# A change to a kernel

A Trainium2 kernel in raw Bass. Each change is traced through the code before it is run; then its result is given, and at the end why.

## The inputs

From the reference program:

~~~python
kernel_name = 'mk_flamingo_gated_d4_seqx_r8_5a6b1c'
~~~

The reference program's inputs, by name, type and shape:

~~~text
x: float32 [8, 56, 256]
ctx_2048: float32 [8, 1500, 256]
mask_BxS2_ik0: int32 [8, 1500]
mask_BxS2_bf1: bool [8, 1500]
g_xattn: float32 [4]
g_ffn: float32 [4]
L0_xattn_Wq: float32 [256, 256]
L0_xattn_bq: float32 [256]
L0_xattn_Wk: float32 [256, 256]
L0_xattn_bk: float32 [256]
L0_xattn_Wv: float32 [256, 256]
L0_xattn_bv: float32 [256]
L0_xattn_Wo: float32 [256, 256]
L0_xattn_bo: float32 [256]
L0_xattn_ln_gamma: float32 [256]
L0_xattn_ln_beta: float32 [256]
L0_xattn_residual_scale: float32 []
L0_ffn_w_gate_router: float32 [8, 256]
L0_ffn_w_gate_proj: float32 [8, 96, 256]
L0_ffn_w_up_proj: float32 [8, 96, 256]
L0_ffn_w_down_proj: float32 [8, 256, 96]
L1_xattn_Wq: float32 [256, 256]
L1_xattn_Wk: float32 [256, 64]
L1_xattn_Wv: float32 [256, 64]
L1_xattn_Wo: float32 [256, 256]
L1_ffn_gate_w: float32 [32, 256]
L1_ffn_Wg: float32 [32, 96, 256]
L1_ffn_Wu: float32 [32, 96, 256]
L1_ffn_Wd: float32 [32, 256, 96]
L2_xattn_Wq: float32 [256, 256]
L2_xattn_Wg: float32 [256, 256]
L2_xattn_bg: float32 [256]
L2_xattn_Wkv: float32 [512, 256]
L2_xattn_Wo: float32 [256, 256]
L2_ffn_W_router: float32 [256, 8]
L2_ffn_We_gate: float32 [8, 256, 176]
L2_ffn_We_up: float32 [8, 256, 176]
L2_ffn_We_down: float32 [8, 176, 256]
L2_ffn_Ws_gate: float32 [256, 352]
L2_ffn_Ws_up: float32 [256, 352]
L2_ffn_Ws_down: float32 [352, 256]
L3_xattn_Wq: float32 [256, 256]
L3_xattn_bq: float32 [256]
L3_xattn_Wkv: float32 [256, 512]
L3_xattn_bkv: float32 [512]
L3_xattn_Wp: float32 [256, 256]
L3_xattn_bp: float32 [256]
L3_ffn_wa: float32 [256, 16]
L3_ffn_rg: float32 [16, 256, 128]
L3_ffn_rgb: float32 [16, 128]
L3_ffn_rw1: float32 [16, 256, 128]
L3_ffn_rb1: float32 [16, 128]
L3_ffn_rw2: float32 [16, 128, 256]
L3_ffn_rb2: float32 [16, 256]
L3_ffn_sg: float32 [2, 256, 128]
L3_ffn_sgb: float32 [2, 128]
L3_ffn_sw1: float32 [2, 256, 128]
L3_ffn_sb1: float32 [2, 128]
L3_ffn_sw2: float32 [2, 128, 256]
L3_ffn_sb2: float32 [2, 256]
~~~

## The kernel

This version passes the check below. Parts that the changes do not touch are left out, as marked.

~~~python
import math
import numpy as np
import concourse.bass as bass
from concourse import mybir
from contextlib import ExitStack
FP32 = mybir.dt.float32
BF16 = mybir.dt.bfloat16
U32 = mybir.dt.uint32
I32 = mybir.dt.int32
U8 = mybir.dt.uint8
ALU = mybir.AluOpType
ACT = mybir.ActivationFunctionType
X_AXIS = mybir.AxisListType.X
XY_AXES = mybir.AxisListType.XY
B, S, D = 8, 56, 256
N_TOK = B * S
TT, NT = 112, 4
T = 1500
KP, KN = 125, 12
KC = 500
H, HD = 16, 16
# ... lines 22 to 26 left out
class Stage:
    def __init__(self, nc, name):
        self.nc, self.name, self.stack, self.semaphores = nc, name, ExitStack(), []
    def sb(self, name, shape, dt=FP32):
        return self.stack.enter_context(self.nc.sbuf_tensor(f"{self.name}_{name}", shape, dt))
    def ps(self, name, shape, dt=FP32):
        return self.stack.enter_context(self.nc.psum_tensor(f"{self.name}_{name}_ps", shape, dt))
    def sem(self, name):
        self.semaphores.append(self.stack.enter_context(self.nc.semaphore(f"{self.name}_{name}")))
        return self.semaphores[-1]
    def sems(self, name, n):
        return [self.sem(f"{name}{k}") for k in range(n)]
    def start_at_one(self, *semaphores):
        flat = list(semaphores)
        while any(isinstance(x, list) for x in flat):
            flat = [y for x in flat for y in (x if isinstance(x, list) else [x])]
        for k, x in enumerate(flat):
            (self.nc.sync, self.nc.gpsimd, self.nc.scalar, self.nc.vector)[k % 4].sem_inc(x, 1)
# ... lines 45 to 59 left out
def in_order(engine, sem, start=0):
    count = [start]
    def link(instruction):
        count[0] += 1
        instruction.then_inc(sem, 1)
        engine.wait_ge(sem, count[0])
        return count[0]
# ... lines 67 to 70 left out
        loaded, gates_raw_ready = st.sem("loaded"), st.sem("gates_raw_ready")
# ... lines 72 to 92 left out
def norm_stage(P, k):
    nc = P.nc
    with Stage(nc, f"norm{k}") as st:
# ... lines 96 to 101 left out
        dve_step, var_ready, std_ready = st.sem("dve_step"), st.sem("var_ready"), st.sem("std_ready")
# ... lines 103 to 132 left out
def ffn_stage(P, k, E, n, F, routing, weight_e, biased=False):
    nc, dram = P.nc, P.dram
    with Stage(nc, f"ffn{k}") as st:
# ... lines 136 to 166 left out
        router_done, dve_step, logits_ready = st.sem("router_done"), st.sem("dve_step"), st.sem("logits_ready")
# ... lines 168 to 221 left out
        def _(act):
# ... lines 223 to 230 left out
            with act.Fori(0, n // 2) as i:
                for s in range(2):
                    act.wait_ge(gate_done[s], i + 1)
                    act.wait_ge(h_ready[s], i + 1)
                    if biased:
                        nc.scalar.activation(act_g[:, s, :], gate_ps[s][0:F, 0:N_TOK], ACT.Gelu,
                                             bias=b_gate[:, s]).then_inc(act_ready[s], 1)
# ... lines 238 to 330 left out
def xattn0_stage(P):
    nc, dram = P.nc, P.dram
    HH = 8
    with Stage(nc, "xa0") as st:
# ... lines 335 to 339 left out
        zeros = st.sb("zeros", [KP, HH * S])
        escale, ebias = ([st.sb(f"{n}{s}", [KP, KN]) for s in range(2)] for n in ("escale", "ebias"))
        qT = st.sb("qT", [128, 2, N_TOK])
        oT = st.sb("oT", [128, 2, N_TOK])
# ... lines 344 to 351 left out
        num, den, rden, unit = (st.sb(n, [128, S]) for n in ("num", "den", "rden", "unit"))
# ... lines 353 to 359 left out
        loaded, ctx_loaded = st.sem("loaded"), st.sems("ctx_loaded", 2)
# ... lines 361 to 364 left out
        exp_done, pv_done, acc_done = st.sems("exp_done", 3), st.sems("pv_done", 3), st.sems("acc_done", 3)
        den_done, taken = st.sem("den_done"), st.sems("taken", 2)
        dve_step, scale_ready = st.sem("dve_step"), st.sems("scale_ready", 2)
# ... lines 368 to 372 left out
        PER = 9
# ... lines 374 to 388 left out
        def _(pe):
# ... lines 390 to 396 left out
            with pe.Fori(0, B // 2) as i:
                for s in range(2):
# ... lines 399 to 414 left out
                    def weigh(m):
                        h, n = m // KN, m % KN
                        pe.wait_ge(exp_done[m % 3], RU * b + m // 3 + 2)
                        if n == 0:
                            pe.wait_ge(taken[h], b + 1)
                            pe.wait_ge(proj_free[0], PER * b + PER + 1)
                            pe.wait_ge(proj_free[1], PER * b + PER + 1)
                        nc.tensor.matmul(pv_ps[h][:, 0:HH * S], v[s][:, n, h * 128:(h + 1) * 128], probs[m % 3][:],
                                         start=(n == 0), stop=(n == KN - 1)).then_inc(pv_done[m % 3], 1)
# ... lines 424 to 478 left out
        def _(act):
# ... lines 480 to 483 left out
            with act.Fori(0, B // 2) as i:
                for s in range(2):
                    b = 2 * i + s
                    act.wait_ge(att_done[s], i + 1)
                    for u in range(6):
                        h, c3 = u // 3, u % 3
                        act.wait_ge(proj_done[u % 2], PER * b + u // 2 + 1)
                        nc.scalar.activation(kT[s][:, h, c3 * KC:(c3 + 1) * KC], proj_ps[u % 2][:, 0:KC], ACT.Identity,
                                             bias=bk[:, h:h + 1]).then_inc(proj_free[u % 2], 1)
                    for m in range(M):
# ... lines 494 to 499 left out
                        nc.scalar.activation(probs[m % 3][:], clipped[m % 3][:], ACT.Exp, bias=ebias[s][:, at:at + 1],
                                             scale=escale[s][:, at:at + 1]).then_inc(exp_done[m % 3], 1)
# ... lines 502 to 504 left out
        def _(dve):
# ... lines 506 to 509 left out
            with dve.Fori(0, B // 2) as i:
                for s in range(2):
# ... lines 512 to 520 left out
                    def take(h):
                        E0 = 9 * (2 * b + h)
                        steps = [0]
                        def done(ins):
                            steps[0] += 1
                            ins.then_inc(dve_step, 1)
                            dve.wait_ge(dve_step, 2 + E0 + steps[0])
# ... lines 528 to 568 left out
def xattn1_stage(P):
    nc, dram = P.nc, P.dram
    G, HG, GD = 4, 4, 64
    R, NR = 128, 7
    KA = GD + 3
    with Stage(nc, "xa1") as st:
# ... lines 575 to 578 left out
        oT = st.sb("oT", [GD, HG, N_TOK])
# ... lines 580 to 582 left out
        qA = [st.sb(f"qA{s}", [KA, G, HG, S]) for s in range(2)]
# ... lines 584 to 586 left out
        negmax, den, rden = st.sb("negmax", [R, NR]), st.sb("den", [R, NR]), st.sb("rden", [R, NR])
# ... lines 588 to 592 left out
        loaded, ctx_loaded, keep_loaded = st.sem("loaded"), st.sems("ctx_loaded", 2), st.sems("keep_loaded", 2)
        q_done, q_ready = st.sem("q_done"), st.sem("q_ready")
        proj_done, proj_free = st.sem("proj_done"), st.sem("proj_free")
        qA_ready, mask_ready, pv_done = st.sems("qA_ready", 2), st.sems("mask_ready", 2), st.sems("pv_done", 2)
        score_done, max_done, exp_done, norm_done = (st.sem("score_done"), st.sem("max_done"), st.sem("exp_done"),
                                                     st.sem("norm_done"))
        turn_done, turn_free = st.sems("turn_done", 2), st.sems("turn_free", 2)
        rows_done, dve_step, taken, o_done = st.sem("rows_done"), st.sem("dve_step"), st.sem("taken"), st.sem("o_done")
# ... lines 601 to 603 left out
        PER = 5
# ... lines 605 to 622 left out
        def _(pe):
# ... lines 624 to 632 left out
            with pe.Fori(0, B // 2) as i:
                for s in range(2):
# ... lines 635 to 642 left out
                    for half in range(2):
                        pe.wait_ge(proj_free, PER * b + 3 + half + 1)
                        for n in range(6):
                            t0 = (half * 6 + n) * KP
# ... lines 647 to 659 left out
                    def turn_and_weigh(r):
                        pe.wait_ge(norm_done, NR * b + r + 1)
                        for q in range(QT):
# ... lines 663 to 666 left out
                            for n in range(4):
                                t0 = (q * 4 + n) * KP
# ... lines 669 to 703 left out
        def _(act):
# ... lines 705 to 707 left out
            with act.Fori(0, B // 2) as i:
                for s in range(2):
# ... lines 710 to 723 left out
                    for r in range(NR):
                        act.wait_ge(max_done, NR * b + r + 1)
                        nc.scalar.activation(probs[r % 2][:], score_ps[:, :, 0:KC], ACT.Exp, bias=negmax[:, r:r + 1],
                                             accum_out=den[:, r:r + 1]).then_inc(exp_done, 1)
# ... lines 728 to 731 left out
        def _(dve):
# ... lines 733 to 740 left out
            with dve.Fori(0, B // 2) as i:
                for s in range(2):
# ... lines 743 to 765 left out
                    dve.wait_ge(dve_step, (NR + 1) * b + NR + 1)
# ... lines 767 to 772 left out
def xattn2_stage(P):
    nc, dram = P.nc, P.dram
    with Stage(nc, "xa2") as st:
# ... lines 776 to 780 left out
        gateT, oT = st.sb("gateT", [128, 2, N_TOK]), st.sb("oT", [128, 2, N_TOK])
        ctxT = [st.sb(f"ctxT{s}", [128, KT, T]) for s in range(2)]
        RING = 3
# ... lines 784 to 786 left out
        rden = st.sb("rden", [128, 2, S])
        kv_ps = [st.ps(f"kv{r}", [128, 512]) for r in range(RING)]
        sum_ps = [st.ps(f"sum{h}", [128, 512]) for h in range(2)]
        out_ps = st.ps("out", [128, 512])
        q_ps = [st.ps(f"q{h}", [128, 512]) for h in range(2)]
        loaded, ctx_loaded = st.sem("loaded"), st.sems("ctx_loaded", 2)
        q_done, q_low, q_exp, gate_done, gate_ready = (st.sem("q_done"), st.sem("q_low"), st.sem("q_exp"),
                                                       st.sem("gate_done"), st.sem("gate_ready"))
        kv_done, low_done, relu_done, exp_done = (st.sems(n, RING) for n in ("kv_done", "low_done", "relu_done", "exp_done"))
        fk_done, used = st.sems("fk_done", RING), st.sems("used", RING)
        v_done = st.sems("v_done", RING)
        sum_done, sum_read, out_done, out_read = st.sems("sum_done", 2), st.sem("sum_read"), st.sem("out_done"), st.sem("out_read")
        dve_step, o_done, dve_q = st.sem("dve_step"), st.sem("o_done"), st.sem("dve_q")
# ... lines 800 to 815 left out
        def _(pe):
            load_wait(pe, loaded, N_LOADS)
            for w, done in ((wq, q_done), (wg, gate_done)):
                for h in range(2):
# ... lines 820 to 824 left out
                    last.then_inc(done, 1)
# ... lines 826 to 860 left out
            pe.wait_ge(out_read, B + 1)
# ... lines 862 to 867 left out
        def _(act):
            load_wait(act, loaded, N_LOADS)
            for h in range(2):
                act.wait_ge(q_low, 2 * h + 1)
                nc.scalar.activation(eq[:, h, :], lq[:, h, :], ACT.Exp).then_inc(q_exp, 1)
            for h in range(2):
                act.wait_ge(gate_done, h + 1)
                nc.scalar.activation(gateT[:, h, :], q_ps[h][:, 0:N_TOK], ACT.Sigmoid, bias=bg[:, h:h + 1]).then_inc(gate_ready, 1)
            with act.Fori(0, B // 2) as i:
                for s in range(2):
                    b = 2 * i + s
                    for n in range(KN):
# ... lines 880 to 884 left out
                        nc.scalar.activation(ek[r][:], low[r][:], ACT.Exp).then_inc(exp_done[r], 1)
        @block.vector
        def _(dve):
# ... lines 888 to 893 left out
            for h in range(2):
                dve.wait_ge(q_exp, h + 1)
                dve.wait_ge(q_low, 4)
                nc.vector.tensor_tensor(fq[:, h, :], fq[:, h, :], eq[:, h, :], ALU.add).then_inc(dve_q, 1)
            dve.wait_ge(loaded, 16 * N_LOADS)
            with dve.Fori(0, B // 2) as i:
                for s in range(2):
                    b = 2 * i + s
                    for n in range(KN):
                        r = n % RING
                        dve.wait_ge(kv_done[r], RU * b + n // RING + 1)
                        dve.wait_ge(exp_done[r], RU * b + n // RING + 1)
# ... lines 906 to 913 left out
                        dve.wait_ge(exp_done[r], RU * b + n // RING + 2)
                        nc.vector.tensor_tensor(fk[r][:], pos[r][:], ek[r][:], ALU.add).then_inc(fk_done[r], 1)
# ... lines 916 to 923 left out
                    nc.vector.tensor_scalar(rden[:], view[:, :, 1, :], 1e-6, None, ALU.add).then_inc(dve_step, 1)
                    dve.wait_ge(dve_step, 3 * b + 1)
                    nc.vector.reciprocal(rden[:], rden[:]).then_inc(dve_step, 1)
                    dve.wait_ge(dve_step, 3 * b + 2)
                    nc.vector.tensor_tensor(rden[:], view[:, :, 0, :], rden[:], ALU.mult).then_inc(dve_step, 1)
                    dve.wait_ge(dve_step, 3 * b + 3)
# ... lines 930 to 936 left out
ROUND = 12582912.0
def xattn3_stage(P):
    nc = P.nc
    P.kT_dram = nc.dram_tensor("k_parts", (3, D, B, T), BF16).ap()
    P.qT_dram = nc.dram_tensor("q_parts", (3, D, N_TOK), BF16).ap()
    with Stage(nc, "xa3") as keep:
        values = keep.sb("values", [128, B * KN * D])
        P.v32 = values[0:KP].rearrange("p (n d) -> p n d", d=D)
        halves = values[0:KP].bitcast(BF16).rearrange("p (a n) -> p a n", a=4)
        P.v8 = values[0:KP].bitcast(BF16)[:, 0:B * KN * D].rearrange("p (n d) -> p n d", d=D)
        P.vpad = [halves[:, 2 + s, :].rearrange("p (n d) -> p n d", d=128) for s in range(2)]
        P.v_scale = keep.sb("v_scale", [128, 2])
        P.oT = keep.sb("oT", [128, 2, N_TOK])
        P.rden = keep.sb("rden", [TT, NT, H])
# ... lines 951 to 954 left out
def xattn3_keys(P):
    nc, dram = P.nc, P.dram
    KE = KP + 1
    with Stage(nc, "xa3k") as st:
        wkv, bkv = st.sb("wkv", [128, KT, 2 * D]), st.sb("bkv", [128, 2 * D])
        ident16 = st.sb("ident16", [128, 128], BF16)
# ... lines 961 to 963 left out
        scale, inv = ([st.sb(f"{n}{s}", [KP, KN, H]) for s in range(2)] for n in ("scale", "inv"))
        part = [st.sb(f"part{x}", [KP, KN, D], BF16) for x in range(3)]
        turned = [st.sb(f"turned{r}", [128, T], BF16) for r in range(2)]
        RING = 3
# ... lines 968 to 970 left out
        loaded, ctx_loaded, ident_ready = st.sem("loaded"), st.sems("ctx_loaded", 2), st.sem("ident_ready")
        kv_done, kv_read = st.sems("kv_done", RING), st.sems("kv_read", RING)
        dve_step = st.sem("dve_step")
        ints_ready, khat_done = st.sems("ints_ready", 2), st.sems("khat_done", 2)
        part_done = [st.sems(f"part{x}_done", 2) for x in range(3)]
        part_turned = [st.sems(f"part{x}_turned", 2) for x in range(3)]
        rest_done = [st.sems(f"rest{x}_done", 2) for x in range(2)]
        turn_done, copied, stored = st.sems("turn_done", 2), st.sems("copied", 2), st.sems("stored", 2)
# ... lines 979 to 1018 left out
        def _(pool):
            with pool.Fori(0, B // 2) as i:
                for s in range(2):
                    pool.wait_ge(ints_ready[s], i + 2)
                    nc.gpsimd.tensor_tensor(by_head(kb[s][:]), by_head(ints[:]), wide(scale[s][:]), ALU.mult).then_inc(khat_done[s], 1)
                for s in range(2):
                    pool.wait_ge(part_done[1][s], i + 2)
                    nc.gpsimd.tensor_tensor(kb[s][:], kb[s][:], part[1][:], ALU.subtract).then_inc(rest_done[1][s], 1)
        @block.scalar
        def _(act):
            with act.Fori(0, B // 2) as i:
                for s in range(2):
                    b = 2 * i + s
                    for x, source in enumerate((khat_done, rest_done[0], rest_done[1])):
# ... lines 1033 to 1036 left out
                        nc.scalar.activation(part[x][:], kb[s][:], ACT.Copy).then_inc(part_done[x][s], 1)
                        for h in range(2):
                            act.wait_ge(turn_done[h], 3 * b + x + 2)
                            act.wait_ge(stored[h], 16 * (3 * b + x) + 1)
                            nc.scalar.activation(turned[h][:].rearrange("p (a n t) -> p a n t", a=2, n=6),
                                                 turn_ps[h][:, :, 0:6 * KE].rearrange("p a (n t) -> p a n t", t=KE)[:, :, :, 0:KP], ACT.Copy).then_inc(copied[h], 1)
# ... lines 1043 to 1045 left out
            for h in range(2):
                act.wait_ge(stored[h], 16 * 3 * B + 1)
        @block.vector
        def _(dve):
            dve.wait_ge(loaded, 32)
            nc.vector.tensor_copy(ident16[:], P.ident[:]).then_inc(ident_ready, 1)
            with dve.Fori(0, B // 2) as i:
                for s in range(2):
# ... lines 1054 to 1062 left out
                    steps = [0]
                    def done(ins):
                        steps[0] += 1
                        ins.then_inc(dve_step, 1)
                        dve.wait_ge(dve_step, 4 * b + steps[0])
# ... lines 1068 to 1073 left out
                    nc.vector.tensor_scalar(ints[:], ints[:], ROUND, -ROUND, ALU.add, ALU.add).then_inc(ints_ready[s], 1)
                for s in range(2):
                    dve.wait_ge(part_done[0][s], i + 2)
                    nc.vector.tensor_tensor(kb[s][:], kb[s][:], part[0][:], ALU.subtract).then_inc(rest_done[0][s], 1)
def xattn3_values_queries(P):
    nc, dram = P.nc, P.dram
    with Stage(nc, "xa3q") as st:
# ... lines 1081 to 1085 left out
        scale, inv = st.sb("scale", [TT, NT, H]), st.sb("inv", [TT, NT, H])
        part = [st.sb(f"part{x}", [TT, NT, D], BF16) for x in range(3)]
        ident16 = st.sb("ident16", [128, 128], BF16)
        partT = st.sb("partT", [128, 3, 2, N_TOK], BF16)
        q_ps = st.ps("q_ps", [128, NT, D])
        vt_ps, row_ps = st.ps("vt", [128, 512]), st.ps("row", [128, 512])
        turn_ps = [st.ps(f"turn{r}", [128, 1024], BF16) for r in range(2)]
        loaded, q_done, vmax_done, vt_done = st.sem("loaded"), st.sem("q_done"), st.sem("vmax_done"), st.sem("vt_done")
        diag_done, row_done, dve_step = st.sem("diag_done"), st.sem("row_done"), st.sem("dve_step")
# ... lines 1095 to 1097 left out
        def _(sp):
            sp.dma_start(wq[:], dram["x3_wq"].rearrange("(c p) n -> p c n", p=128)).then_inc(loaded, 16)
            sp.dma_start(bq[:], dram["x3_bq"]).then_inc(loaded, 16)
            for x in range(3):
                sp.wait_ge(copied, 2 * x + 2)
                sp.dma_start(P.qT_dram[x].rearrange("(h p) t -> p h t", p=128), partT[:, x]).then_inc(stored, 16)
            sp.wait_ge(stored, 48)
        @block.tensor
        def _(pe):
# ... lines 1107 to 1113 left out
            for x in range(3):
                for h in range(2):
# ... lines 1116 to 1118 left out
                    for j in range(NT):
                        last = nc.tensor.transpose(turn_ps[k % 2][:, j * TT:(j + 1) * TT], part[x][:, j, h * 128:(h + 1) * 128],
                                                   ident16[0:TT, 0:TT])
# ... lines 1122 to 1131 left out
        def _(act):
            for k in range(6):
                act.wait_ge(turn_done, k + 1)
                nc.scalar.activation(partT[:, k // 2, k % 2, :], turn_ps[k % 2][:, 0:N_TOK], ACT.Copy).then_inc(copied, 1)
        @block.vector
        def _(dve):
            link = in_order(dve, dve_step)
            load_wait(dve, loaded, 2)
            nc.vector.tensor_copy(ident16[:], P.ident[:])
            dve.wait_ge(q_done, 1)
            link(nc.vector.tensor_tensor(q[:], q_ps[0:TT], bq[0:TT, :].unsqueeze(1).broadcast_to([TT, NT, D]), ALU.add))
            link(nc.vector.tensor_scalar(q[:], q[:], 0.25, None, ALU.mult))
            def groups(t):
                return t.rearrange("p j (h e) -> p (j h) e", e=HD)
            def wide(t):
                return t.rearrange("p j h -> p (j h)").unsqueeze(2).broadcast_to([TT, NT * H, HD])
            link(nc.vector.tensor_reduce(scale[:].rearrange("p j h -> p (j h)"), groups(q[:]), X_AXIS, ALU.max, apply_absolute_value=True))
            link(nc.vector.tensor_scalar(scale[:], scale[:], 1.0 / 127.0, 1e-8, ALU.mult, ALU.max))
            link(nc.vector.reciprocal(inv[:], scale[:]))
            link(nc.vector.tensor_tensor(groups(qi[:]), groups(q[:]), wide(inv[:]), ALU.mult))
            link(nc.vector.tensor_scalar(qi[:], qi[:], ROUND, -ROUND, ALU.add, ALU.add))
            link(nc.vector.tensor_tensor(groups(q[:]), groups(qi[:]), wide(scale[:]), ALU.mult))
            for x in range(2):
                link(nc.vector.tensor_copy(part[x][:], q[:]))
                link(nc.vector.tensor_tensor(q[:], q[:], part[x][:], ALU.subtract))
            nc.vector.tensor_copy(part[2][:], q[:]).then_inc(parts_done, 1)
            nc.vector.tensor_reduce(vmax[:], P.v32.rearrange("p n d -> p d n"), X_AXIS, ALU.max, apply_absolute_value=True)\
                .then_inc(vmax_done, 1)
            dve.wait_ge(vt_done, 1)
            link(nc.vector.tensor_reduce(P.v_scale[:], vt_ps[:, 0:2 * KP].rearrange("p (h t) -> p h t", h=2), X_AXIS, ALU.max))
            link(nc.vector.tensor_scalar(P.v_scale[:], P.v_scale[:], 1.0 / 127.0, 1e-8, ALU.mult, ALU.max))
            link(nc.vector.reciprocal(vinv[:], P.v_scale[:]))
            for h in range(2):
                last = nc.vector.tensor_scalar(vdiag[:, h, :], P.ident[:], vinv[:, h:h + 1], None, ALU.mult)
            last.then_inc(diag_done, 1)
            dve.wait_ge(row_done, 1)
            link(nc.vector.tensor_copy(vinv_row[:], row_ps[0:KP, 0:D]))
            for b in range(B):
# ... lines 1170 to 1189 stand in the diff
        negmax, esum = st.sb("negmax", [TT, NT, NC]), st.sb("esum", [TT, NT, NC])
        diff, corr = st.sb("diff", [TT, NT, NC]), st.sb("corr", [TT, NT, NC])
        negm, m_rest = st.sb("negm", [TT, NT]), st.sb("m_rest", [TT, NT])
# ... lines 1193 to 1351 stand in the diff
        wp, bp = st.sb("wp", [128, 2, D]), st.sb("bp", [128, D])
        wide = st.sb("wide", [TT, NT, D])
        delta = st.sb("delta", [TT, NT, D])
        turn_ps = [st.ps(f"turn{h}", [128, 512]) for h in range(2)]
        o_ps = st.ps("o", [128, NT, D])
        loaded, wide_done, turn_done, oT_ready, o_done = (
            st.sem(n) for n in ("loaded", "wide_done", "turn_done", "oT_ready", "o_done"))
        dve_step = st.sem("dve_step")
        block = st.block()
        @block.sync
        def _(sp):
            sp.dma_start(wp[:], dram["x3_wp"].rearrange("(c p) n -> p c n", p=128)).then_inc(loaded, 16)
            sp.dma_start(bp[:], dram["x3_bp"]).then_inc(loaded, 16)
        @block.tensor
        def _(pe):
            pe.wait_ge(wide_done, 1)
            for h in range(2):
                for j in range(NT):
                    last = nc.tensor.transpose(turn_ps[h][:, j * TT:(j + 1) * TT], wide[:, j, h * 128:(h + 1) * 128],
                                               P.ident[0:TT, 0:TT])
                last.then_inc(turn_done, 1)
            load_wait(pe, loaded, 2)
            pe.wait_ge(oT_ready, 2)
            for j in range(NT):
                for h in range(2):
                    last = nc.tensor.matmul(o_ps[0:TT, j, :], P.oT[:, h, j * TT:(j + 1) * TT], wp[:, h, :],
                                            start=(h == 0), stop=(h == 1))
            last.then_inc(o_done, 1)
        @block.vector
        def _(dve):
            link = in_order(dve, dve_step)
            nc.vector.tensor_copy(wide[:].rearrange("p j (h e) -> p (j h) e", e=HD),
                                  P.rden[:].rearrange("p j h -> p (j h)").unsqueeze(2).broadcast_to([TT, NT * H, HD])).then_inc(wide_done, 1)
            for h in range(2):
                dve.wait_ge(turn_done, h + 1)
                nc.vector.tensor_tensor(P.oT[:, h, :], P.oT[:, h, :], turn_ps[h][:, 0:N_TOK], ALU.mult).then_inc(oT_ready, 1)
            dve.wait_ge(o_done, 1)
            link(nc.vector.tensor_tensor(delta[:], o_ps[0:TT], bp[0:TT, :].unsqueeze(1).broadcast_to([TT, NT, D]), ALU.add))
            nc.vector.scalar_tensor_tensor(P.x[:], delta[:], P.gates[0:TT, 3:4], P.x[:], ALU.mult, ALU.add)
# ... lines 1391 to 1399 left out
    P = Program(nc, dram, out)
    with ExitStack() as stack:
        def sb(name, shape, dt=FP32):
            return stack.enter_context(nc.sbuf_tensor("s_" + name, shape, dt))
        P.x, P.xn = sb("x", [TT, NT, D]), sb("xn", [TT, NT, D])
        P.xnT = sb("xnT", [128, KT, N_TOK])
        P.ident, P.ones = sb("ident", [128, 128]), sb("ones", [128, 128])
        P.head_mask, P.iota = sb("head_mask", [128, 8]), sb("iota", [128, 32])
        P.gates = sb("gates", [128, 9])
# ... lines 1409 to 1426 left out
def laid_out(i):
# ... lines 1428 to 1430 left out
    def rows(a):
        return np.broadcast_to(a, (128, a.size))
    def halves(a):
        return a.reshape(2, 128).T
# ... lines 1435 to 1438 left out
    d["head_mask"] = (p[:, None] // HD == np.arange(8)[None]).astype(np.float32)
# ... lines 1440 to 1502 left out
~~~

## The check

Each version is built for the chip and then run in the instruction-level simulator with its race detector on. The run must end, and the outputs must be finite and agree with the reference within bounds. A version can fail by a data race, a semaphore race, a deadlock, NaN or inf, wrong values, a read of memory that it has not written, or a refusal by the build. The simulator fills memory that was never written with NaN and refuses most reads of bytes that still belong to an earlier tile. The race detector takes semaphore waits and drains, with what follows from them, as order. Queue order serves between TensorE's matmuls and transposes, except in the row-tile case below; on another engine it does not order a compute instruction's write after an earlier compute instruction's read, whatever the distance. It also counts as data races, when nothing orders them, two engines on one PSUM bank and 32-partition quadrant, reads included; two matmuls from different row tiles of one tiling mode into one bank and quadrant; and two Pool instructions in which different Q7 cores both read or both write the same 16 partitions, the cores being counted from each operand's start partition. A wait on an engine's compute instruction covers its earlier compute instructions. Most reads of SBUF or PSUM bytes last written under another tensor's name are refused, padding included.

## Change 1, to the kernel above

~~~diff
--- before.py
+++ after.py
@@ -1170,20 +1170,33 @@
                 link(nc.vector.tensor_tensor(vscaled[0][:], P.v32[:, b * KN:(b + 1) * KN, :],
                                              vinv_row[:].unsqueeze(1).broadcast_to([KP, KN, D]), ALU.mult))
                 link(nc.vector.tensor_scalar(P.v8[:, b * KN:(b + 1) * KN, :], vscaled[0][:], ROUND, -ROUND, ALU.add, ALU.add))
+def attend_order(span, *streams):
+    return [(name, k) for _, name, k in sorted((first + k * step, name, k) for name, count, first, step in streams for k in range(count))
+            if span is None or k < span]
 def xattn3_attend(P):
     nc, dram = P.nc, P.dram
     NK = B * KN
-    CHUNK = 3 * KC
-    NA, NC = NT * (B * T // CHUNK), B * T // CHUNK
+    CHUNK = 2 * KC
+    NC = B * T // CHUNK
+    NA = NT * NC
     NG = NK // 3
-    PER = (NA + NG) // 2
+    PER_A, PER_G = NA // 2, NG // 2
+    QUARTERS = 4
+    GQ = NG // QUARTERS
     QROWS, MROWS = 6 * HD, 3
     K_PART, Q_PART = (0, 0, 0, 1, 1, 2), (0, 1, 2, 0, 1, 0)
+    A_FIRST, A_STEP = 2.0, 27.0 / NA
+    PE_ORDER = [("first", NA, A_FIRST - 1.7, A_STEP), ("keys", NG, 2 - 0.8, 1.0), ("weigh", NG, 2 - 0.7, 1.0),
+                ("turn", 1, 30.5, 1.0)]
+    ACT_ORDER = [("first", NA, A_FIRST, A_STEP), ("exp", NG, 0.0, 1.0), ("rows", 1, 30.6, 1.0), ("corr", 1, 30.7, 1.0)]
+    DVE_ORDER = [("first", NA, A_FIRST - 0.9, A_STEP), ("round", NG, 0.9, 1.0), ("split", 1, 29.5, 1.0),
+                 ("den", 1, 31.5, 1.0)]
     with Stage(nc, "xa3a") as st:
         kS = [st.sb(f"kS{s}", [QROWS + MROWS, B * T], BF16) for s in range(2)]
-        qS = [st.sb(f"qS{s}", [QROWS + MROWS, N_TOK], BF16) for s in range(2)]
+        qA = [st.sb(f"qA{s}", [QROWS, N_TOK], BF16) for s in range(2)]
+        qB = [st.sb(f"qB{s}", [QROWS + MROWS, N_TOK], BF16) for s in range(2)]
         vpad = P.vpad
-        zeros = st.sb("zeros", [KP, N_TOK], BF16)
+        zeros, ones16 = st.sb("zeros", [KP, N_TOK], BF16), st.sb("ones16", [KP, HD], BF16)
         ident16 = st.sb("ident16", [128, 128], BF16)
         e = [st.sb(f"e{r}", [KP, 3, N_TOK]) for r in range(2)]
         r8 = [st.sb(f"r8{r}", [KP, 3, N_TOK], BF16) for r in range(2)]
@@ -1193,159 +1206,242 @@
         m_parts = st.sb("m_parts", [TT, NT, MROWS], BF16)
         den, rden_h = st.sb("den", [TT, NT]), st.sb("rden_h", [TT, NT])
         ln255 = st.sb("ln255", [128, 1])
-        ring = [st.ps(f"ring{p}", [128, 3, 512]) for p in range(2)]
-        misc_ps = st.ps("misc", [128, 1024], BF16)
+        first_ps = [st.ps(f"first{p}", [128, 2, 512]) for p in range(2)]
+        keys_ps = st.ps("keys", [128, 3, 512])
         out_ps = st.ps("out", [128, 512])
-        prep, head_loaded, head_done, vpad_ready = st.sem("prep"), st.sems("head_loaded", 2), st.sems("head_done", 2), st.sems("vpad_ready", 2)
-        mm_done, exp_done = st.sems("mm_done", 2), st.sems("exp_done", 2)
-        max_done, split_done, mT_done, m_ready = st.sem("max_done"), st.sem("split_done"), st.sem("mT_done"), st.sem("m_ready")
-        diff_done, corr_done, rden_done = st.sem("diff_done"), st.sem("corr_done"), st.sem("rden_done")
+        mT_ps = first_ps[0][QROWS:QROWS + MROWS, 0, :].bitcast(BF16)
+        prep, vpad_ready = st.sem("prep"), st.sems("vpad_ready", 2)
+        qA_loaded, qB_loaded = st.sems("qA_loaded", 2), st.sems("qB_loaded", 2)
+        k_loaded = [st.sems(f"k_loaded{s}_", QUARTERS) for s in range(2)]
+        first_scored, first_summed, max_done = st.sems("first_scored", 2), st.sems("first_summed", 2), st.sem("max_done")
+        keys_scored, keys_exp = st.sem("keys_scored"), st.sem("keys_exp")
+        split_done, mT_done, m_ready = st.sem("split_done"), st.sem("mT_done"), st.sem("m_ready")
+        diff_done, corr_done = st.sem("diff_done"), st.sem("corr_done")
         round_done, pv_done = st.sems("round_done", 2), st.sems("pv_done", 2)
         dve_step, half_done, half_read = st.sem("dve_step"), st.sem("half_done"), st.sem("half_read")
         pool_step = st.sem("pool_step")
-        st.start_at_one(head_done, exp_done, round_done, pv_done)
+        st.start_at_one(first_summed, keys_exp, round_done, pv_done)
         block = st.block()
         @block.sync
         def _(sp):
-            for half in range(2):
-                with sp.Fori(0, 4) as i:
-                    for s in range(2):
-                        sp.wait_ge(head_done[s], 4 * half + i + 1)
-                        row = (8 * half + 2 * i + s) * HD
-                        for g in range(6):
-                            sp.dma_start(qS[s][g * HD:(g + 1) * HD, :], P.qT_dram[Q_PART[g], bass.ds(row, HD), :]).then_inc(head_loaded[s], 16)
-                            sp.dma_start(kS[s][g * HD:(g + 1) * HD, :].rearrange("p (b t) -> p b t", b=B),
-                                         P.kT_dram[K_PART[g], bass.ds(row, HD), :, :]).then_inc(head_loaded[s], 16)
+            def load_queries(t, loaded, row):
+                for g in range(6):
+                    sp.dma_start(t[g * HD:(g + 1) * HD, :], P.qT_dram[Q_PART[g], bass.ds(row, HD), :]).then_inc(loaded, 16)
+            def load_keys(s, quarter, row):
+                b0, nb = quarter * B // QUARTERS, B // QUARTERS
+                for g in range(6):
+                    sp.dma_start(kS[s][g * HD:(g + 1) * HD, b0 * T:(b0 + nb) * T].rearrange("p (b t) -> p b t", b=nb),
+                                 P.kT_dram[K_PART[g], bass.ds(row, HD), b0:b0 + nb, :]).then_inc(k_loaded[s][quarter], 16)
+            for s in range(2):
+                load_queries(qA[s], qA_loaded[s], s * HD)
+                for quarter in range(QUARTERS):
+                    load_keys(s, quarter, s * HD)
+                load_queries(qB[s], qB_loaded[s], s * HD)
+            with sp.Fori(0, H // 2 - 1) as i:
+                for s in range(2):
+                    h = 2 * i + s
+                    sp.wait_ge(first_scored[1], PER_A * h + PER_A)
+                    load_queries(qA[s], qA_loaded[s], (h + 2) * HD)
+                    for quarter in range(QUARTERS):
+                        sp.wait_ge(keys_scored, NG * h + GQ * (quarter + 1))
+                        load_keys(s, quarter, (h + 2) * HD)
+                    load_queries(qB[s], qB_loaded[s], (h + 2) * HD)
         @block.gpsimd
         def _(pool):
             link = in_order(pool, pool_step)
+            ones_wide = ones16[:].unsqueeze(1).broadcast_to([KP, NK, HD])
+            link(nc.gpsimd.memset(ones16[:], 1.0))
+            for s in range(2):
+                link(nc.gpsimd.memset(kS[s][QROWS:QROWS + MROWS, :], 1.0))
+            link(nc.gpsimd.memset(zeros[:], 0.0))
+            link(nc.gpsimd.memset(ln255[:], math.log(255.0)))
             for s in range(2):
                 link(nc.gpsimd.memset(vpad[s], 0.0))
-                link(nc.gpsimd.memset(kS[s][QROWS:QROWS + MROWS, :], 1.0))
-            link(nc.gpsimd.memset(zeros[:], 0.0))
-            nc.gpsimd.memset(ln255[:], math.log(255.0)).then_inc(prep, 1)
+            nc.gpsimd.memset(negmax[:], 0.0).then_inc(prep, 1)
+            for s in range(2):
+                nc.gpsimd.tensor_tensor(vpad[s][:, :, s * HD:(s + 1) * HD], P.v8[:, :, s * HD:(s + 1) * HD], ones_wide, ALU.mult)\
+                    .then_inc(vpad_ready[s], 1)
+            with pool.Fori(0, H // 2 - 1) as i:
+                for s in range(2):
+                    h = 2 * i + s
+                    pool.wait_ge(pv_done[1], PER_G * h + PER_G + 1)
+                    nc.gpsimd.tensor_tensor(vpad[s][:, :, bass.ds(i % 4 * (2 * HD) + s * HD, HD)], P.v8[:, :, 0:HD], P.v8[:, :, 0:HD],
+                                            ALU.subtract).then_inc(pool_step, 1)
+                    pool.wait_ge(pool_step, 7 + h + 1)
+                    nc.gpsimd.tensor_tensor(vpad[s][:, :, bass.ds((i + 1) % 4 * (2 * HD) + s * HD, HD)], P.v8[:, :, bass.ds((h + 2) * HD, HD)],
+                                            ones_wide, ALU.mult).then_inc(vpad_ready[s], 1)
         @block.tensor
         def _(pe):
+            def first(h, s, hs, a):
+                p, c, j = a % 2, a // NT, a % NT
+                if a == 0:
+                    pe.wait_ge(qA_loaded[s], 96 * hs + 96)
+                if a % (NA // QUARTERS) == 0:
+                    pe.wait_ge(k_loaded[s][a // (NA // QUARTERS)], 96 * hs + 96)
+                pe.wait_ge(first_summed[p], PER_A * h + a // 2 + 1)
+                for k in range(2):
+                    t0 = c * CHUNK + k * KC
+                    last = nc.tensor.matmul(first_ps[p][0:TT, k, 0:KC], qA[s][0:QROWS, j * TT:(j + 1) * TT],
+                                            kS[s][0:QROWS, t0:t0 + KC], start=True, stop=True)
+                last.then_inc(first_scored[p], 1)
+            def turn(h):
+                pe.wait_ge(split_done, h + 1)
+                pe.wait_ge(first_summed[0], PER_A * h + PER_A + 1)
+                for j in range(NT):
+                    last = nc.tensor.transpose(mT_ps[:, j * TT:(j + 1) * TT], m_parts[:, j, :], ident16[0:TT, 0:TT])
+                last.then_inc(mT_done, 1)
+            def keys(h, s, hs, g):
+                if g == 0:
+                    pe.wait_ge(m_ready, h + 1)
+                    pe.wait_ge(qB_loaded[s], 96 * hs + 96)
+                pe.wait_ge(keys_exp, NG * h + g + 1)
+                for k in range(3):
+                    t0 = (3 * g + k) * KP
+                    last = nc.tensor.matmul(keys_ps[0:KP, k, 0:N_TOK], kS[s][:, t0:t0 + KP], qB[s][:], start=True, stop=True)
+                last.then_inc(keys_scored, 1)
+            def weigh(h, s, hs, g):
+                if g == 0:
+                    pe.wait_ge(vpad_ready[s], hs + 1)
+                pe.wait_ge(round_done[g % 2], PER_G * h + g // 2 + 2)
+                for k in range(3):
+                    last = nc.tensor.matmul(out_ps[:, 0:N_TOK], vpad[s][:, 3 * g + k, :], r8[g % 2][:, k, :],
+                                            start=False, stop=False, skip_group_check=True)
+                last.then_inc(pv_done[g % 2], 1)
+            def head(i, s, more=True):
+                h = 2 * i + s
+                following = (h + 1, 1 - s, i + s)
+                for what, k in attend_order(None, *PE_ORDER):
+                    if what == "first" and more:
+                        first(*following, k)
+                    elif what == "turn" and more:
+                        turn(h + 1)
+                    elif what == "keys" and k + 2 < NG:
+                        keys(h, s, i, k + 2)
+                    elif what == "keys" and more:
+                        keys(*following, k + 2 - NG)
+                    elif what == "weigh":
+                        weigh(h, s, i, k)
             pe.wait_ge(prep, 2)
+            for a in range(NA):
+                first(0, 0, 0, a)
+            turn(0)
+            for g in range(2):
+                keys(0, 0, 0, g)
             for half in range(2):
                 if half:
                     pe.wait_ge(half_read, 1)
                 nc.tensor.matmul(out_ps[:, 0:N_TOK], zeros[:, 0:128], zeros[:], start=True, stop=False, skip_group_check=True)
-                with pe.Fori(0, 4) as i:
+                with pe.Fori(4 * half, 4 + 3 * half) as i:
                     for s in range(2):
-                        h = 8 * half + 2 * i + s
-                        hs = 4 * half + i
-                        pe.wait_ge(head_loaded[s], 192 * hs + 192)
-                        for a in range(NA):
-                            p, j, c = a % 2, a // NC, a % NC
-                            pe.wait_ge(exp_done[p], PER * h + a // 2 + 1)
-                            for k in range(3):
-                                t0 = c * CHUNK + k * KC
-                                last = nc.tensor.matmul(ring[p][0:TT, k, 0:KC], qS[s][0:QROWS, j * TT:(j + 1) * TT],
-                                                        kS[s][0:QROWS, t0:t0 + KC], start=True, stop=True)
-                            last.then_inc(mm_done[p], 1)
-                        pe.wait_ge(split_done, h + 1)
-                        for j in range(NT):
-                            last = nc.tensor.transpose(misc_ps[QROWS:QROWS + MROWS, j * TT:(j + 1) * TT], m_parts[:, j, :],
-                                                       ident16[0:TT, 0:TT])
-                        last.then_inc(mT_done, 1)
-                        pe.wait_ge(m_ready, h + 1)
-                        def weigh(g):
-                            pe.wait_ge(round_done[g % 2], NG // 2 * h + g // 2 + 2)
-                            if g == 0:
-                                pe.wait_ge(vpad_ready[s], hs + 1)
-                            for k in range(3):
-                                last = nc.tensor.matmul(out_ps[:, 0:N_TOK], vpad[s][:, 3 * g + k, :], r8[g % 2][:, k, :],
-                                                        start=False, stop=False, skip_group_check=True)
-                            last.then_inc(pv_done[g % 2] if g < NG - 1 else head_done[s], 1)
-                        for g in range(NG):
-                            p = g % 2
-                            pe.wait_ge(exp_done[p], PER * h + NA // 2 + g // 2 + 1)
-                            for k in range(3):
-                                t0 = (3 * g + k) * KP
-                                last = nc.tensor.matmul(ring[p][0:KP, k, 0:N_TOK], kS[s][:, t0:t0 + KP], qS[s][:], start=True, stop=True)
-                            last.then_inc(mm_done[p], 1)
-                            if g >= 2:
-                                weigh(g - 2)
-                        weigh(NG - 2)
-                        weigh(NG - 1)
+                        head(i, s)
+                if half:
+                    head(H // 2 - 1, 0)
+                    head(H // 2 - 1, 1, more=False)
                 nc.tensor.matmul(out_ps[:, 0:N_TOK], zeros[:, 0:128], zeros[:], start=False, stop=True, skip_group_check=True)\
                     .then_inc(half_done, 1)
         @block.scalar
         def _(act):
+            def first(h, a):
+                p, c, j = a % 2, a // NT, a % NT
+                act.wait_ge(max_done, NA * h + a + 1)
+                nc.scalar.activation(first_ps[p][0:TT, :, 0:KC], first_ps[p][0:TT, :, 0:KC], ACT.Exp,
+                                     bias=negmax[:, j, c:c + 1], accum_out=esum[:, j, c:c + 1]).then_inc(first_summed[p], 1)
+            def rows(h, s):
+                act.wait_ge(mT_done, h + 1)
+                nc.scalar.activation(qB[s][QROWS:QROWS + MROWS, :], mT_ps[:, 0:N_TOK], ACT.Copy).then_inc(m_ready, 1)
+            def correction(h):
+                act.wait_ge(diff_done, h + 1)
+                nc.scalar.activation(corr[:], diff[:], ACT.Exp).then_inc(corr_done, 1)
+            def exponential(h, g):
+                act.wait_ge(keys_scored, NG * h + g + 1)
+                act.wait_ge(round_done[g % 2], PER_G * h + g // 2 + 1)
+                nc.scalar.activation(e[g % 2][:], keys_ps[0:KP, :, 0:N_TOK], ACT.Exp, bias=ln255[0:KP, :]).then_inc(keys_exp, 1)
+            def head(i, s, more=True):
+                h = 2 * i + s
+                for what, k in attend_order(None, *ACT_ORDER):
+                    if what == "exp":
+                        exponential(h, k)
+                    elif what == "first" and more:
+                        first(h + 1, k)
+                    elif what == "rows" and more:
+                        rows(h + 1, 1 - s)
+                    elif what == "corr" and more:
+                        correction(h + 1)
             act.wait_ge(prep, 2)
+            for a in range(NA):
+                first(0, a)
+            rows(0, 0)
+            correction(0)
             for half in range(2):
-                with act.Fori(0, 4) as i:
+                with act.Fori(4 * half, 4 + 3 * half) as i:
                     for s in range(2):
-                        h = 8 * half + 2 * i + s
-                        for a in range(NA):
-                            p, j, c = a % 2, a // NC, a % NC
-                            act.wait_ge(max_done, NA * h + a + 1)
-                            nc.scalar.activation(ring[p][0:TT, :, 0:KC], ring[p][0:TT, :, 0:KC], ACT.Exp,
-                                                 bias=negmax[:, j, c:c + 1], accum_out=esum[:, j, c:c + 1]).then_inc(exp_done[p], 1)
-                        act.wait_ge(mT_done, h + 1)
-                        nc.scalar.activation(qS[s][QROWS:QROWS + MROWS, :], misc_ps[QROWS:QROWS + MROWS, 0:N_TOK], ACT.Copy)\
-                            .then_inc(m_ready, 1)
-                        for g in range(NG):
-                            p = g % 2
-                            act.wait_ge(mm_done[p], PER * h + NA // 2 + g // 2 + 1)
-                            act.wait_ge(round_done[p], NG // 2 * h + g // 2 + 1)
-                            nc.scalar.activation(e[p][:], ring[p][0:KP, :, 0:N_TOK], ACT.Exp, bias=ln255[0:KP, :]).then_inc(exp_done[p], 1)
-                            if g == 1:
-                                act.wait_ge(diff_done, h + 1)
-                                nc.scalar.activation(corr[:], diff[:], ACT.Exp).then_inc(corr_done, 1)
-                act.wait_ge(half_done, half + 1)
-                nc.scalar.activation(P.oT[:, half, :], out_ps[:, 0:N_TOK], ACT.Copy, scale=P.v_scale[:, half:half + 1]).then_inc(half_read, 1)
+                        head(i, s)
+                if half:
+                    head(H // 2 - 1, 0)
+                    head(H // 2 - 1, 1, more=False)
         @block.vector
         def _(dve):
+            def first(h, a):
+                p, c, j = a % 2, a // NT, a % NT
+                dve.wait_ge(first_scored[p], PER_A * h + a // 2 + 1)
+                nc.vector.tensor_reduce(negmax[:, j, c:c + 1], first_ps[p][0:TT, :, 0:KC], XY_AXES, ALU.max, negate=True)\
+                    .then_inc(max_done, 1)
+            def split(h):
+                steps = [0]
+                def done(ins):
+                    steps[0] += 1
+                    ins.then_inc(dve_step, 1)
+                    dve.wait_ge(dve_step, 8 * h + steps[0])
+                dve.wait_ge(max_done, NA * h + NA)
+                done(nc.vector.tensor_reduce(negm[:], negmax[:], X_AXIS, ALU.min))
+                done(nc.vector.tensor_copy(m_parts[:, :, 0], negm[:]))
+                done(nc.vector.tensor_tensor(m_rest[:], negm[:], m_parts[:, :, 0], ALU.subtract))
+                done(nc.vector.tensor_copy(m_parts[:, :, 1], m_rest[:]))
+                done(nc.vector.tensor_tensor(m_rest[:], m_rest[:], m_parts[:, :, 1], ALU.subtract))
+                nc.vector.tensor_copy(m_parts[:, :, 2], m_rest[:]).then_inc(split_done, 1)
+                nc.vector.tensor_tensor(diff[:], negm[:].unsqueeze(2).broadcast_to([TT, NT, NC]), negmax[:], ALU.subtract)\
+                    .then_inc(diff_done, 1)
+            def denominators(h):
+                steps = [5]
+                def done(ins):
+                    steps[0] += 1
+                    ins.then_inc(dve_step, 1)
+                    dve.wait_ge(dve_step, 8 * h + steps[0])
+                dve.wait_ge(corr_done, h + 1)
+                done(nc.vector.tensor_tensor(corr[:], corr[:], esum[:], ALU.mult))
+                done(nc.vector.tensor_reduce(den[:], corr[:], X_AXIS, ALU.add))
+                done(nc.vector.reciprocal(rden_h[:], den[:]))
+                nc.vector.tensor_scalar(P.rden[:, :, bass.ds(h, 1)].rearrange("p j o -> p (j o)"), rden_h[:], 1.0 / 255.0, None, ALU.mult)
+            def rounded(h, g):
+                dve.wait_ge(keys_exp, NG * h + g + 2)
+                dve.wait_ge(pv_done[g % 2], PER_G * h + g // 2 + 1)
+                nc.vector.tensor_scalar(r8[g % 2][:], e[g % 2][:], ROUND, -ROUND, ALU.add, ALU.add).then_inc(round_done[g % 2], 1)
+            def head(i, s, more=True):
+                h = 2 * i + s
+                for what, k in attend_order(None, *DVE_ORDER):
+                    if what == "round":
+                        rounded(h, k)
+                    elif what == "first" and more:
+                        first(h + 1, k)
+                    elif what == "split" and more:
+                        split(h + 1)
+                    elif what == "den" and more:
+                        denominators(h + 1)
             nc.vector.tensor_copy(ident16[:], P.ident[:]).then_inc(prep, 1)
             dve.wait_ge(prep, 2)
+            for a in range(NA):
+                first(0, a)
+            split(0)
+            denominators(0)
             for half in range(2):
-                with dve.Fori(0, 4) as i:
+                with dve.Fori(4 * half, 4 + 3 * half) as i:
                     for s in range(2):
-                        h = 8 * half + 2 * i + s
-                        hs = 4 * half + i
-                        dve.wait_ge(head_done[s], hs + 1)
-                        steps = [0]
-                        def done(ins):
-                            steps[0] += 1
-                            ins.then_inc(dve_step, 1)
-                            dve.wait_ge(dve_step, 9 * h + steps[0])
-                        done(nc.vector.tensor_scalar(vpad[s][:, :, bass.ds((i + 3) % 4 * (2 * HD) + s * HD, HD)], P.v8[:, :, 0:HD], 0.0, None,
-                                                     ALU.mult))
-                        nc.vector.tensor_scalar(vpad[s][:, :, bass.ds((2 * i + s) * HD, HD)], P.v8[:, :, bass.ds(h * HD, HD)],
-                                                1.0, None, ALU.mult).then_inc(vpad_ready[s], 1)
-                        for a in range(NA):
-                            p, j, c = a % 2, a // NC, a % NC
-                            dve.wait_ge(mm_done[p], PER * h + a // 2 + 1)
-                            nc.vector.tensor_reduce(negmax[:, j, c:c + 1], ring[p][0:TT, :, 0:KC], XY_AXES, ALU.max, negate=True)\
-                                .then_inc(max_done, 1)
-                        dve.wait_ge(max_done, NA * h + NA)
-                        done(nc.vector.tensor_reduce(negm[:], negmax[:], X_AXIS, ALU.min))
-                        done(nc.vector.tensor_copy(m_parts[:, :, 0], negm[:]))
-                        done(nc.vector.tensor_tensor(m_rest[:], negm[:], m_parts[:, :, 0], ALU.subtract))
-                        done(nc.vector.tensor_copy(m_parts[:, :, 1], m_rest[:]))
-                        done(nc.vector.tensor_tensor(m_rest[:], m_rest[:], m_parts[:, :, 1], ALU.subtract))
-                        nc.vector.tensor_copy(m_parts[:, :, 2], m_rest[:]).then_inc(split_done, 1)
-                        nc.vector.tensor_tensor(diff[:], negm[:].unsqueeze(2).broadcast_to([TT, NT, NC]), negmax[:], ALU.subtract)\
-                            .then_inc(diff_done, 1)
-                        for g in range(NG):
-                            p = g % 2
-                            dve.wait_ge(exp_done[p], PER * h + NA // 2 + g // 2 + 2)
-                            if g // 2:
-                                dve.wait_ge(pv_done[p], (NG // 2 - p) * h + g // 2 + 1)
-                            elif p == 0:
-                                dve.wait_ge(pv_done[0], NG // 2 * h + 1)
-                            else:
-                                dve.wait_ge(head_done[1 - s], hs + s + 1)
-                            nc.vector.tensor_scalar(r8[p][:], e[p][:], ROUND, -ROUND, ALU.add, ALU.add).then_inc(round_done[p], 1)
-                            if g == 2:
-                                dve.wait_ge(corr_done, h + 1)
-                                done(nc.vector.tensor_tensor(corr[:], corr[:], esum[:], ALU.mult))
-                                done(nc.vector.tensor_reduce(den[:], corr[:], X_AXIS, ALU.add))
-                                done(nc.vector.reciprocal(rden_h[:], den[:]))
-                                nc.vector.tensor_scalar(P.rden[:, :, bass.ds(h, 1)].rearrange("p j o -> p (j o)"), rden_h[:], 1.0 / 255.0, None,
-                                                        ALU.mult)
+                        head(i, s)
+                if half:
+                    head(H // 2 - 1, 0)
+                    head(H // 2 - 1, 1, more=False)
+                dve.wait_ge(half_done, half + 1)
+                nc.vector.tensor_scalar(P.oT[:, half, :], out_ps[:, 0:N_TOK], P.v_scale[:, half:half + 1], None, ALU.mult).then_inc(half_read, 1)
 def xattn3_out(P):
     nc, dram = P.nc, P.dram
     with Stage(nc, "xa3o") as st:
~~~

### Trace

1. Hunks in order.
- `attend_order` is new. It sorts (time, name, k) tuples into a static issue order.
- Constants: CHUNK 1500→1000, NC=12, NA=48, NG=32, PER_A=24, PER_G=16, GQ=8, A_STEP=0.5625.
- SBUF: `qS` becomes `qA` and `qB`; `ones16` is added; `negmax`, `esum`, `diff` and `corr` widen with NC.
- PSUM: `first_ps` 2×2 banks, `keys_ps` 3, `out_ps` 1; `mT_ps` is a bf16 view of `first_ps[0]` at partitions 96-98, bank 0.
- Semaphores: `qA_loaded`, `qB_loaded`, `k_loaded[s][quarter]`, `first_scored`, `first_summed`, `keys_scored`, `keys_exp`; `head_done` is gone.
- SP: loads by quarter. Pool: takes over the `vpad` updates. PE, ACT and DVE: next head's first pass interleaved with this head's second pass. The `P.oT` copy moves from ACT to DVE.

2. Space. PSUM is 4+3+1 = 8 banks, exactly full. SBUF grows by about 1792 (the third and fourth query tiles) + 32 + 256 bytes. `kS` 48000, queries 3584, `e` 10752, `r8` 5376, `values` 98304 and the rest stay near 185 KB, well under the limit.

3. Loads. A chunk is 1000 columns and a quarter is 2 batches, 3000 columns. `first` waits at a=0,12,24,36, where c=0,3,6,9, so t0=0,3000,6000,9000: each matches its quarter. Reload of quarter q waits `keys_scored >= 32h+8(q+1)`; groups 0..7 read columns 0..2999, so the last reader of quarter 0 is g=7, value 32h+8. `qA` reload waits `first_scored[1] >= 24h+24`, which is a=47, the last. `qB` reload follows the wait at 32h+32. Six DMAs give 96, and the waits are 96hs+96. A second set on one semaphore is issued only after PE passed the wait for the first, so no partial sum can meet a wait. `following` passes hs=i+s: head 2i+1 gives i, head 2i+2 gives i+1, both right. The loop's last h is 13, loading head 15.

4. First-pass ring. `first_summed` starts at 1; PE wants 24h+a//2+1, which means the same-parity a-2 is summed. DVE waits `first_scored[p] >= 24h+a//2+1`, ACT waits `max_done >= 48h+a+1`. PE write → DVE read → ACT in-place exp → PE write is a closed chain, so no two engines share a bank.

5. Is `mT_ps` overwritten or read in conflict? `turn` waits `first_summed[0] >= 24h+25`, all 24 even chunks of the head plus the start value. The next `first(…,0)` wants only 24(h+1)+1, the same value, which does not order it after ACT's `rows`. But in PE_ORDER turn is 30.5 and keys k=30 is 31.2, which is the next head's g=0 with `pe.wait_ge(m_ready, h + 1)`. All following `first` calls come after it on PE. In the prologue `turn(0)` is followed by `keys(0,0,0,0)`, the same guard. The transposes write 4×112 = 448 bf16 slots, even runs at 4-byte starts, which the Trainium skill's PSUM page says land at their own addresses. `rows` reads exactly 448. Later matmuls use start=True, so bits do not matter.

6. Second pass. `keys_ps` is single: PE g waits `keys_exp >= 32h+g+1` (start 1, so g-1 is read); ACT waits `keys_scored >= 32h+g+1`. `e`: ACT g waits `round_done >= 16h+g//2+1`, so round g-2 is done. `r8`: DVE waits `pv_done >= 16h+g//2+1`, so weigh g-2 is done. Weigh waits `round_done >= 16h+g//2+2`. All match; for g=31 they are 16h+16 for exp and round and 16h+17 for weigh.

7. Deadlock from the interleaving? PE first a at 0.3+0.5625a waits ACT first a-2 at 0.875+0.5625a, nominally later. ACT before that point has exp k only for k ≤ 0.875+0.5625a; exp k needs keys k, at PE time k-0.8 ≤ 0.075+0.5625a, earlier than the waiting `first`. At a=2: PE has issued first 0,1, keys g=2 and weigh 0 (times 0.3, 0.8625, 1.2, 1.3). ACT runs exp 0, 1, 2 (the tie at 2.0 sorts "exp" ahead) and then first 0. DVE does round 0 at 0.9, then first 0 at 1.1. Nothing circles. Middle, a=24: PE 13.8, ACT needs exp up to 14, keys 14 is at 13.2. Fine.

8. End of a head. Split 29.5, PE keys g=31 at 30.2 (needs exp 30 at 30.0), turn 30.5, rows 30.6, corr 30.7, exp 31 at 31, next g=0 at 31.2, den 31.5, next g=1 at 32.2. That last one needs exp(h+1,0), which is ACT's first item in the next call; it needs next g=0 scored and round 30, both before. It closes. At the half boundary DVE waits `half_done` after round 31, while PE needs only that round for weigh 31. Then PE waits `half_read`, which DVE gives. The loops cover i=0..3, then 4..6, then two explicit calls for i=7; the last has more=False.

9. DVE temporaries. `dve_step`: split takes 8h+1..5, den `steps=[5]` takes 8h+6..8. Consistent. Next split rewrites `m_parts`, `m_rest` and `negm`, and next `first` rewrites `negmax`: are earlier unlinked reads ordered? Den waits `corr_done`. ACT issued corr after `diff_done`, covering DVE's last reads, and after `rows` waited `mT_done`, covering the transposes. ACT's bias reads of `negmax` are covered by `first_summed` through PE. `esum` is rewritten only after `max_done` from a DVE instruction behind the linked den steps. `rden_h`'s last read is covered by a later diff/corr wait. `diff` and `corr` are likewise covered.

10. Pool. Links: ones16, kS0, kS1, zeros, ln255, vpad0, vpad1 make 7; the loop waits 7+h+1, so 8 at h=0 and 21 at h=13. Right. The kS memsets start at partition 96 on other operand cores, yet each is waited on. PE starts after `prep >= 2`, one from Pool's last memset and one from DVE. Pool waits `pv_done[1] >= 16h+17`, weigh g=31 of head h, before touching `vpad[s]`. It clears columns i%4·32+16s and fills (i+1)%4·32+16s from `v8` at (h+2)·16. For h=6, i=3: clears 96, fills 0 with head 8's values: the first slot of half 1. Weigh g=0 waits `vpad_ready[s] >= hs+1`: initial 1, then 2. `v8` takes bf16 halves 0,1 of `values` and `vpad` halves 2,3, so they are disjoint. v8−v8 is zero since the values are finite integers. No operand is in PSUM, which Pool could not reach.

11. `qB` rows 96-98: ACT writes for head h+1 after `mT_done`, which follows all keys of head h-1 on PE. DMA touches rows 0-95 only. Numbers: negm = min of −chunk maxima, diff = negm−negmax ≤ 0, corr·esum summed gives the denominator; `c = a // NT, j = a % NT` is used alike on PE, DVE and ACT.

12. `out_ps`: the zero matmul with start=True sets bits on the 128×448 region. DVE reads after `half_done`, and PE restarts after `half_read`. A VectorE tensor_scalar from PSUM with a [P,1] scalar is legal. `start_at_one` flattens a mix of list and single semaphore correctly.

13. Weighing: no wait count disagrees, no cycle appears, and every reuse has an ordering chain. The riskiest access is the transpose into `first_ps[0]` rows 96-98 beside the next head's first matmul; it closes on `pe.wait_ge(m_ready, h + 1)` inside `keys` g=0. Residual risk lies in the builder's handling of the offset bitcast view. The forecast is a pass.

Verdict before the run: it passes the check (chance of passing: 88 in 100).

### Result

The version passed the check.

## Why change 1 passed

A near version deadlocked:

~~~text
DeadlockException: Deadlock detected!
simulate(): machine quiescent with 18 timeline(s) still parked — deadlock:
  Core 0: ACT waits for PE, PE waits for ACT.
  The program has branches, so an instruction said to be still to come may never run.
  Core 0: ACT is stuck at I-10946 (Activation, kernel.py:1383): xa3a_half_done (Sem241) is 0 and must be >= 1. PE I-8213 (Matmult, kernel.py:1340) would add 1, but comes 8 instructions after I-8204, where PE is stuck; 1 more instruction would add to it.
  Core 0: PE is stuck at I-8204 (Matmult, kernel.py:1300): xa3a_keys_exp (Sem222) is 257 and must be >= 258. ACT I-10964 (Activation, kernel.py:1358) would a
~~~

From that version to this one:

~~~diff
--- before.py
+++ after.py
@@ -1380,6 +1380,4 @@
                     head(H // 2 - 1, 0)
                     head(H // 2 - 1, 1, more=False)
-                act.wait_ge(half_done, half + 1)
-                nc.scalar.activation(P.oT[:, half, :], out_ps[:, 0:N_TOK], ACT.Copy, scale=P.v_scale[:, half:half + 1]).then_inc(half_read, 1)
         @block.vector
         def _(dve):
@@ -1443,4 +1441,6 @@
                     head(H // 2 - 1, 0)
                     head(H // 2 - 1, 1, more=False)
+                dve.wait_ge(half_done, half + 1)
+                nc.vector.tensor_scalar(P.oT[:, half, :], out_ps[:, 0:N_TOK], P.v_scale[:, half:half + 1], None, ALU.mult).then_inc(half_read, 1)
 def xattn3_out(P):
     nc, dram = P.nc, P.dram
~~~

The fragile place is the boundary after head 7. In `head(3, 1)`, PE already issues the next head's keys groups. `keys(8, 0, 4, 1)` waits `keys_exp >= 32*8+1+1 = 258`, and 257 is the start value plus 256 exponentials of heads 0 to 7. The missing increment comes from `exponential(8, 0)`. ACT issues it only as the first item of half 1's first `head` call.

The near version put `act.wait_ge(half_done, half + 1)` before that call. PE signals `half_done` only after this keys group and the last `weigh`. The message shows exactly this pair: PE has 257 and needs 258, while ACT waits for `half_done` at 0.

In the passing version the wait is `dve.wait_ge(half_done, half + 1)`. DVE has issued every rounding of head 7 by then, so `exponential(8, 0)` finds `round_done[0] >= 129` (1 + 128) and `weigh` of g=31 finds its rounding done. ACT is free to run it, PE reaches `half_done`, DVE copies `out_ps`, and `half_read` lets PE clear the bank.

The deciding rule comes from the code: an engine that waits for the half's end must not owe an increment that PE needs before that end.

The trace in hindsight. The forecast was right. Step 8 decided it: it notes that keys g=1 of the next head needs exp(h+1,0), "which is ACT's first item in the next call", and that DVE holds the `half_done` wait after round 31. It never asked what an ACT wait there would do. Step 13 named the `mT_ps` transpose as the riskiest access, which the near run does not bear on. The total near 185 KB in step 2 leans partly on left-out shapes such as `KT`. The pass settles step 13's doubt about the offset bitcast view for the build and the simulator; a chip run is not run.

To carry over. When a software pipeline lets PE run the next iteration's groups before it signals the end of a block, check for each engine that waits on that signal whether it owes PE an increment that it issues only after the wait.
